# A change to a kernel

A Trainium2 kernel in raw Bass. Each change is traced through the code before it is run; then its result is given, and at the end why.

## The inputs

From the reference program:

~~~python
kernel_name = 'mk_adj_ffn_d2_adj_r2_3c74ca'
~~~

The reference program's inputs, by name, type and shape:

~~~text
x: float32 [128, 64, 128]
adj: int32 [128, 64, 64]
nodemask: float32 [128, 64]
L0_gnn_weight: float32 [3, 128, 128]
L0_gnn_w_ih: float32 [384, 128]
L0_gnn_w_hh: float32 [384, 128]
L0_gnn_b_ih: float32 [384]
L0_gnn_b_hh: float32 [384]
L0_ffn_Wg: float32 [8, 128]
L0_ffn_bg: float32 [8]
L0_ffn_W1: float32 [8, 512, 128]
L0_ffn_b1: float32 [8, 512]
L0_ffn_W2: float32 [8, 128, 512]
L0_ffn_b2: float32 [8, 128]
L1_gnn_W_fwd: float32 [128, 128]
L1_gnn_W_bwd: float32 [128, 128]
L1_gnn_W_loop: float32 [128, 128]
L1_gnn_Wg_fwd: float32 [128, 128]
L1_gnn_Wg_bwd: float32 [128, 128]
L1_gnn_Wg_loop: float32 [128, 128]
L1_gnn_b_fwd: float32 [39, 128]
L1_gnn_b_bwd: float32 [39, 128]
L1_gnn_b_loop: float32 [1, 128]
L1_gnn_bg_fwd: float32 [39, 128]
L1_gnn_bg_bwd: float32 [39, 128]
L1_gnn_bg_loop: float32 [1, 128]
L1_ffn_Wr: float32 [128, 8]
L1_ffn_br: float32 [8]
L1_ffn_ln_g: float32 [8, 128]
L1_ffn_ln_b: float32 [8, 128]
L1_ffn_W1: float32 [8, 128, 512]
L1_ffn_b1: float32 [8, 512]
L1_ffn_W2: float32 [8, 512, 128]
L1_ffn_b2: float32 [8, 128]
~~~

## The kernel

This version passes the check below. Parts that the changes do not touch are left out, as marked.

~~~python
from contextlib import ExitStack
import concourse.bass as bass
from concourse import mybir
F32 = mybir.dt.float32
F16 = mybir.dt.float16
I32 = mybir.dt.int32
ALU = mybir.AluOpType
ACT = mybir.ActivationFunctionType
AX_X = mybir.AxisListType.X
P = 128
NODES = 64
E = 8
HID = 512
CH = HID // P
LAYERS = 3
GT = 4
GW = GT * P
BLK = 512
RING = 3
RELS = 39
AS = 16.0
WS = 64.0
PS = AS * WS
EPS = 1e-5
BIG = 3.0e38
def flat(ap):
    return ap.rearrange("p a b -> p (a b)")
def wait_from(eng, sem, value):
    if not isinstance(value, int) or value > 0:
        eng.wait_ge(sem, value)
# ... lines 31 to 34 left out
def program(nc, ins, out):
    TOK = ins["x"].shape[0] * NODES
    NT = TOK // P
    NG = NT // GT
    NBLK = 2 * TOK // BLK + E - 1
    NBLK += -NBLK % RING
    PAIRS = NG // 2
# ... lines 42 to 44 left out
    with ExitStack() as ctx:
        def sb(name, shape, dt, c=ctx):
            return c.enter_context(nc.sbuf_tensor(name, shape, dt))
        slots = nc.dram_tensor("slots", [NBLK * BLK, 2 * P], F16).ap()
        results = nc.dram_tensor("results", [NBLK * BLK, P], F32).ap()
        X = sb("X", [P, NT, P], F32)
        ADJ = sb("ADJ", [P, NT, NODES], I32)
        MASK = sb("MASK", [P, NT, P], F16)
        W1 = sb("W1", [P, 2, E * HID], F16)
        W2 = sb("W2", [P, 2, E * CH * P], F16)
        ROWS = sb("ROWS", [P, NT, 2 * P], F16)
        ident = sb("ident", [P, P], F16)
        identf = sb("identf", [P, P], F32)
        before = sb("before", [P, P], F16)
        ones = sb("ones", [P, P], F16)
        ones16 = sb("ones16", [1, P], F16)
        hold = sb("hold", [P, 1], F32)
        mhalf = sb("mhalf", [P, GT], F32)
        revidx = sb("revidx", [P, E], F32)
        WHH = sb("WHH", [P, 2, 3 * P], F16)
        WIH = sb("WIH", [P, LAYERS, 2, 3 * P], F16)
# ... lines 66 to 72 stand in the diff
        S = sb("S", [P, NT, E], F32)
        prob = sb("prob", [P, 2, NT], F32)
        pos = sb("pos", [P, 2, NT], I32)
        owner = sb("owner", [P, NBLK], I32)
        general = sb("general", [P, 1], I32)
        C_B1A, C_B1B, C_LNG, C_LNB, C_IH, C_HH, C_WG = 0, 32, 64, 72, 80, 83, 86
# ... lines 79 to 85 stand in the diff
        second_weights(nc, ins, locals())
        relational(nc, ins, locals())
        route(nc, locals(), "2")
        scatter(nc, locals(), "2")
        experts(nc, locals(), "2", ACT.Gelu, C_B1B, 1)
        combine(nc, locals())
def setup(nc, ins, k):
    X, ADJ, MASK, W1, W2, ROWS = k["X"], k["ADJ"], k["MASK"], k["W1"], k["W2"], k["ROWS"]
    banks, VT, NT, NBLK = k["banks"], k["VT"], k["NT"], k["NBLK"]
    ident, identf = k["ident"], k["identf"]
    with ExitStack() as ctx:
        def sb(name, shape, dt):
            return ctx.enter_context(nc.sbuf_tensor(name, shape, dt))
        def sem(name):
            return ctx.enter_context(nc.semaphore(name))
        V = sb("V", [P, P], F32)
# ... lines 102 to 114 left out
        loaded = sem("small_loaded")
        x_loaded = sem("x_loaded")
        adj_loaded = sem("adj_loaded")
        w1_loaded, w2_loaded = sem("w1_loaded"), sem("w2_loaded")
        zeroed = sem("slots_zeroed")
# ... lines 120 to 125 stand in the diff
        slots = k["slots"]
        @block.sync
        def _(sp):
            def small(dst, src):
                sp.dma_start(dst, src).then_inc(loaded, 16)
                nsmall[0] += 16
            rows = lambda a: a.rearrange("e (c p) -> (e c) p", p=P)
# ... lines 133 to 161 left out
        def _(pool):
# ... lines 163 to 171 left out
            for m in (ident, identf):
                pool.affine_select(out=m[:, :], in_=m[:, :], compare_op=ALU.not_equal, fill=1.0, base=0,
                                   pattern=[[-1, P]], channel_multiplier=1).then_inc(consts, 1)
            pool.affine_select(out=k["before"][:, :], in_=k["before"][:, :], compare_op=ALU.is_ge, fill=1.0,
# ... lines 176 to 188 stand in the diff
            act.wait_ge(pchain, 1)
            zrows = slots.rearrange("(n p r) c -> n p (r c)", p=P, r=2)
            for n in range(zrows.shape[0]):
# ... lines 192 to 233 left out
        def _(dve):
            done = [0]
            def link(i):
                done[0] += 1
                i.then_inc(vchain, 1)
                dve.wait_ge(vchain, done[0])
# ... lines 240 to 249 left out
            dve.tensor_scalar(flat(k["gate_b"][:, :, :]), flat(gbf[:, :, :]), PS, None, ALU.mult)
            dve.wait_ge(small_ps, 1)
            dve.tensor_copy(VT[:, 0:k["NV"]], banks[0][:, 0:k["NV"]]).then_inc(small_sb, 1)
            for n in range(3):
                dve.wait_ge(small_ps, 5 + 4 * n)
# ... lines 255 to 262 stand in the diff
                dve.wait_ge(small_ps, 14 + l)
                dve.tensor_copy(prod[:, l, :], banks[l][:, 0:3 * P]).then_inc(small_sb, 1)
            dve.wait_ge(small_sb, 7)
            for l in range(LAYERS):
                split(k["WIH"][:, l, 0, :], k["WIH"][:, l, 1, :], prod[:, l, :], WS)
            for n in range(3):
                dve.wait_ge(small_ps, 17 + n)
# ... lines 270 to 275 stand in the diff
                    dve.wait_ge(t_ps, 16)
                dve.scalar_tensor_tensor(out=SPL[:, 1, :], in0=STG[:, :], scalar=WS, in1=SPL[:, 0, :],
                                         op0=ALU.mult, op1=ALU.subtract).then_inc(split_ready, 1)
def normalise(dve, k, x_of, out_of, st, mv, rstd, sems, n):
    stats_done, aggr_done, var_done, rstd_done, norm_done = sems
# ... lines 281 to 288 left out
    i.then_inc(aggr_done, 1)
    dve.wait_ge(aggr_done, n)
    dve.tensor_scalar(mv[:, :, 1], mv[:, :, 1], EPS, None, ALU.add).then_inc(var_done, 1)
    dve.wait_ge(rstd_done, n)
# ... lines 293 to 301 stand in the diff
    return buf[:, bass.ds(t, n), :]
def passes(pe, out, lhs, rhs, start, stop):
# ... lines 304 to 437 stand in the diff
                            .then_inc(n_sb, 1)
# ... lines 439 to 483 stand in the diff
                        dve.wait_ge(agg_hi, n + p + 1)
                        dve.tensor_tensor(agg[p][:, 1, :], AG[p][:, :], agg[p][:, 0, :], ALU.subtract)\
                            .then_inc(agg_lo, 1)
                    def inner(p):
                        dve.wait_ge(r_sb, n + p + 1)
                        dve.scalar_tensor_tensor(out=T[p][:, :], in0=BH[:, :], scalar=gru_b[:, 3:4], in1=R[p][:, :],
                                                 op0=ALU.add, op1=ALU.mult).then_inc(t1, 1)
# ... lines 491 to 557 stand in the diff
    with ExitStack() as ctx:
        def sb(name, shape, dt):
            return ctx.enter_context(nc.sbuf_tensor("r" + tag + name, shape, dt))
        def sem(name):
            return ctx.enter_context(nc.semaphore("r" + tag + name))
# ... lines 563 to 566 left out
        both = sb("both", [P, NT, E], F16)
# ... lines 568 to 579 left out
        block = ctx.enter_context(nc.Block())
        @block.gpsimd
        def _(pool):
            pool.iota(steps[:, :], pattern=[[1, 2 * NBLK]], base=0, channel_multiplier=0,
                      allow_small_or_imprecise_dtypes=True).then_inc(iota_done, 1)
# ... lines 585 to 587 left out
            def link(i):
                done[0] += 1
                i.then_inc(chain, 1)
                dve.wait_ge(chain, done[0])
# ... lines 592 to 644 left out
        def _(pe):
            pe.wait_ge(picked, 1)
            pe.matmul(banks[0][:, 0:NT * E], k["before"][:, :], flat(both[:, :, :]), start=True, stop=True)\
                .then_inc(ranked, 1)
            pe.matmul(banks[1][:, 0:NT * E], k["ones"][:, :], flat(both[:, :, :]), start=True, stop=True)\
                .then_inc(ranked, 1)
        @block.scalar
        def _(act):
            act.wait_ge(picked, 2)
            act.activation(prob[:, 0, :], gap[:, :], ACT.Sigmoid, scale=1 / PS)
            act.activation(prob[:, 1, :], gap[:, :], ACT.Sigmoid, scale=-1 / PS)
def scatter(nc, k, tag):
    with ExitStack() as ctx:
        sent = ctx.enter_context(nc.semaphore("sent" + tag))
        block = ctx.enter_context(nc.Block())
        @block.gpsimd
        def _(pool):
            for t in range(k["NT"]):
                for c in range(2):
# ... lines 664 to 667 left out
def experts(nc, k, tag, func, b1_col, m):
    W1, W2, VT, b2rows, owner, banks, ident = (k[n] for n in ("W1", "W2", "VT", "b2rows", "owner", "banks", "ident"))
# ... lines 670 to 672 left out
    with ExitStack() as ctx:
        def sb(name, shape, dt):
            return ctx.enter_context(nc.sbuf_tensor("e" + tag + name, shape, dt))
        def sem(name):
            return ctx.enter_context(nc.semaphore("e" + tag + name))
        ring = range(RING)
        xs = [sb(f"xs{j}", [P, GT, 2, P], F16) for j in ring]
        xT = [sb(f"xT{j}", [P, 2, BLK], F16) for j in ring]
# ... lines 681 to 685 left out
        xT_ps, xT_sb, h_ps, h_f32, h_hi, h_lo, y_ps, y_sb = (
            sem(n) for n in ("xT_ps", "xT_sb", "h_ps", "h_f32", "h_hi", "h_lo", "y_ps", "y_sb"))
        HB, TB, YB = banks[0:4], banks[4], banks[5:8]
# ... lines 689 to 698 left out
        block = ctx.enter_context(nc.Block())
# ... lines 700 to 766 left out
                def hi(c):
                    act.wait_ge(h_f32, 4 * b + c + 1)
                    act.activation(hs[j][:, 0, c, :], hf[c][:, :], ACT.Copy, scale=AS).then_inc(h_hi, 1)
# ... lines 770 to 777 left out
            def turned(b, j):
                dve.wait_ge(xT_ps, b + 1)
                wait_from(dve, h_ps, 4 * (b - RING + 1))
                dve.tensor_copy(flat(xT[j][:, :, :]), flat(TBh)).then_inc(xT_sb, 1)
            def lo(b, j, c):
                dve.wait_ge(h_hi, 4 * b + c + 1)
                dve.scalar_tensor_tensor(out=hs[j][:, 1, c, :], in0=hf[c][:, :], scalar=AS, in1=hs[j][:, 0, c, :],
                                         op0=ALU.mult, op1=ALU.subtract).then_inc(h_lo, 1)
# ... lines 786 to 800 left out
def second_weights(nc, ins, k):
    W1, W2, VT, MASK, ADJ, banks, ROWS, NT = (k[n] for n in ("W1", "W2", "VT", "MASK", "ADJ", "banks", "ROWS", "NT"))
    with ExitStack() as ctx:
        def sem(name):
            return ctx.enter_context(nc.semaphore("w_" + name))
# ... lines 806 to 811 left out
        up_loaded, down_loaded, gained, up_hi, down_hi, b_ps, chain, ones_set, counted, total, b_new = (
            sem(n) for n in ("up_loaded", "down_loaded", "gained", "up_hi", "down_hi", "b_ps", "chain",
                             "ones_set", "counted", "total", "b_new"))
        block = ctx.enter_context(nc.Block())
        @block.sync
        def _(sp):
            sp.dma_start(up.rearrange("p (e h) -> p e h", e=E),
                         ins["L1_ffn_W1"].rearrange("e d h -> d e h")).then_inc(up_loaded, 16)
            sp.dma_start(down.rearrange("p (n d) -> p n d", d=P),
                         ins["L1_ffn_W2"].rearrange("e (c p) d -> p (e c) d", p=P)).then_inc(down_loaded, 16)
# ... lines 822 to 831 stand in the diff
            act.activation(W1[:, 0, :], G[:, :], ACT.Copy, scale=WS).then_inc(up_hi, 1)
            act.wait_ge(down_loaded, 16)
            act.activation(W2[:, 0, :], down, ACT.Copy, scale=WS).then_inc(down_hi, 1)
        @block.vector
        def _(dve):
# ... lines 837 to 843 left out
            dve.tensor_scalar(few[:, :], few[:, :], 21.0, None, ALU.subtract).then_inc(chain, 1)
            dve.wait_ge(chain, 2)
            dve.tensor_tensor(few[:, :], few[:, :], few[:, :], ALU.mult).then_inc(chain, 1)
            dve.wait_ge(chain, 3)
# ... lines 848 to 853 stand in the diff
            dve.wait_ge(down_hi, 1)
            dve.scalar_tensor_tensor(out=W2[:, 1, :], in0=down, scalar=WS, in1=W2[:, 0, :],
                                     op0=ALU.mult, op1=ALU.subtract)
            dve.wait_ge(b_ps, 1)
            dve.tensor_tensor(VT[:, k["C_B1B"]:k["C_B1B"] + E * CH], VT[:, k["C_B1B"]:k["C_B1B"] + E * CH],
                              banks[0][:, 0:E * CH], ALU.add).then_inc(b_new, 1)
# ... lines 860 to 874 left out
            x = tile_of(k["X"], t0 + q)
# ... lines 876 to 882 left out
def relational(nc, ins, k):
    X, MASK, ADJ, ROWS, WREL, WGATE, S = (k[n] for n in ("X", "MASK", "ADJ", "ROWS", "WREL", "WGATE", "S"))
    ident, banks, NG, NT = k["ident"], k["banks"], k["NG"], k["NT"]
    with ExitStack() as ctx:
        def sb(name, shape, dt):
            return ctx.enter_context(nc.sbuf_tensor("c_" + name, shape, dt))
        def sem(name):
            return ctx.enter_context(nc.semaphore("c_" + name))
        two = range(2)
        G = [[sb(f"G{p}{c}", [P, GT, P], F32) for c in two] for p in two]
        norm = [sb(f"norm{p}", [P, GT, P], F32) for p in two]
        norm2 = [sb(f"norm2{p}", [P, GT, P], F32) for p in two]
        tok = [sb(f"tok{p}", [P, 2, GT, P], F16) for p in two]
        xT = [sb(f"xT{p}", [P, 2, GW], F16) for p in two]
# ... lines 897 to 899 left out
        st, mv, rstd = ([sb(f"{n}{p}", [P, GT, w], F32) for p in two] for n, w in (("st", 6), ("mv", 2), ("rs", 1)))
# ... lines 901 to 905 left out
        VG = sb("VG", [P, 2, P], F32)
        VS = sb("VS", [P, 2, 2, P], F16)
        HOT = sb("HOT", [P, 2, P], F16)
        RV = sb("RV", [P, RELS], F32)
        relrows = nc.dram_tensor("relrows", [RELS, 4 * P], F32).ap()
        gathered = [sem(f"gathered{p}") for p in two]
        half, full = sem("half"), sem("full")
        lns = [sem(n) for n in ("stats", "aggr", "var", "rstd", "norm")]
        hi_a, lo_a, a_ps, a_sb, v_ps, sg_sb, val_sb, v_hi, v_lo, rel_ps, rel_sb, x_rel = (
            sem(n) for n in ("hi_a", "lo_a", "a_ps", "a_sb", "v_ps", "sg_sb", "val_sb", "v_hi", "v_lo",
                             "rel_ps", "rel_sb", "x_rel"))
        hi_b, lo_b, b_ps, b_sb, score_ps, score, hi_c, lo_c = (
            sem(n) for n in ("hi_b", "lo_b", "b_ps", "b_sb", "score_ps", "score", "hi_c", "lo_c"))
# ... lines 919 to 921 left out
        TR, V, RL, SC, GB = banks[0:2], banks[2:4], banks[4:6], banks[6], banks[7]
        TRh = [b[:, :].bitcast(F16).rearrange("p (s n) -> p s n", s=2) for b in TR]
# ... lines 924 to 928 left out
        block = ctx.enter_context(nc.Block())
# ... lines 930 to 1042 left out
            def hi(p, src, done, v, done_hi):
                act.wait_ge(done, v)
                act.activation(flat(tok[p][:, 0, :, :]), flat(src[p][:, :, :]), ACT.Copy, scale=AS).then_inc(done_hi, 1)
# ... lines 1046 to 1084 left out
            def lo(out, src, in1):
                return dve.scalar_tensor_tensor(out=out, in0=src, scalar=AS, in1=in1, op0=ALU.mult, op1=ALU.subtract)
# ... lines 1087 to 1168 left out
def combine(nc, k):
    NG, X = k["NG"], k["X"]
    RG = 4
    with ExitStack() as ctx:
        def sem(name):
            return ctx.enter_context(nc.semaphore("d_" + name))
        G = [[ctx.enter_context(nc.sbuf_tensor(f"d_G{p}{c}", [P, GT, P], F32)) for c in range(2)] for p in range(RG)]
        gathered = [sem(f"gathered{p}") for p in range(RG)]
        half, full, stored = sem("half"), sem("full"), sem("stored")
        block = ctx.enter_context(nc.Block())
        @block.gpsimd
        def _(pool):
            for g in range(NG):
                if g >= RG:
                    pool.wait_ge(full, g - RG + 1)
# ... lines 1184 to 1187 left out
        def _(dve):
# ... lines 1189 to 1195 left out
        def _(sp):
            def group(g):
                sp.wait_ge(full, g + 1)
                sp.dma_start(k["out_v"][:, bass.ds(GT * g, GT), :], tiles_of(X, GT * g, GT)).then_inc(stored, 16)
            turns(sp, NG, group)
            sp.wait_ge(stored, 16 * NG)
# ... lines 1202 to 1208 left out
    arrays, args = {}, {}
# ... lines 1210 to 1214 left out
        args[name] = nc.dram_tensor(f"in_{name}_dram", a.shape, _mybir.dt.from_np(a.dtype), kind="ExternalInput").ap()
    shape = inputs["x"].shape
# ... lines 1217 to 1220 left out
~~~

## The check

Each version is built for the chip and then run in the instruction-level simulator with its race detector on. The run must end, and the outputs must be finite and agree with the reference within bounds. A version can fail by a data race, a semaphore race, a deadlock, NaN or inf, wrong values, a read of memory that it has not written, or a refusal by the build. The simulator fills memory that was never written with NaN and refuses most reads of bytes that still belong to an earlier tile.

## Change 1, to the kernel above

~~~diff
--- before.py
+++ after.py
@@ -66,7 +66,7 @@
         WREL = sb("WREL", [P, 3, 2, 2 * P], F16)
         WGATE = sb("WGATE", [P, 2, 2, E], F16)
         VT = sb("VT", [P, 96], F32)
-        gru_b = sb("gru_b", [P, 4], F32)
+        gru_b = sb("gru_b", [P, 5], F32)
         b2rows = sb("b2rows", [1, 2, 2, E * P], F16)
         relbias = sb("relbias", [1, 2, 2 * P], F16)
         gate_b = sb("gate_b", [P, 2, E], F32)
@@ -79,7 +79,9 @@
         NV = C_WG + E
         banks = [ctx.enter_context(nc.psum_tensor(f"bank{i}", [P, 512], F32)) for i in range(8)]
         setup(nc, ins, locals())
+        first_norm(nc, locals())
         gated_graph(nc, locals())
+        router(nc, locals())
         route(nc, locals(), "1")
         scatter(nc, locals(), "1")
         experts(nc, locals(), "1", ACT.Relu, C_B1A, 0)
@@ -120,6 +122,7 @@
         consts = sem("consts")
         pchain, vchain, achain = sem("pool_chain"), sem("dve_chain"), sem("act_chain")
         small_ps, small_sb = sem("small_ps"), sem("small_sb")
+        mask_zero = sem("mask_zero")
         split_ready, t_ps, t_sb = sem("split_ready"), sem("t_ps"), sem("t_sb")
         nsmall = [0]
         block = ctx.enter_context(nc.Block())
@@ -176,13 +179,7 @@
                                base=0, pattern=[[-1, P]], channel_multiplier=1).then_inc(consts, 1)
             for e in range(E):
                 pool.memset(k["revidx"][:, e:e + 1], float(E - e)).then_inc(pchain, 1)
-            pool.memset(MASK[:, :, :], 0.0).then_inc(pchain, 1)
-            pool.wait_ge(adj_loaded, 16)
-            pool.wait_ge(pchain, 5 + E)
-            pool.tensor_scalar(MASK[0:NODES, :, 0:NODES], ADJ[0:NODES, :, :], 0, 0, ALU.is_equal, ALU.is_equal)\
-                .then_inc(pchain, 1)
-            pool.wait_ge(pchain, 6 + E)
-            pool.tensor_scalar(MASK[NODES:P, :, NODES:P], ADJ[NODES:P, :, :], 0, 0, ALU.is_equal, ALU.is_equal)
+            pool.memset(MASK[:, :, :], 0.0).then_inc(mask_zero, 1)
         @block.scalar
         def _(act):
             act.dma_start(ADJ[:, :, :], k["adj_v"]).then_inc(adj_loaded, 16)
@@ -255,8 +252,9 @@
                 dve.tensor_copy(flat(ST[:, 4 * n:4 * n + 4, :]), banks[1 + n][:, :]).then_inc(small_sb, 1)
             dve.wait_ge(small_sb, 4)
             dve.tensor_tensor(k["gru_b"][:, 0:2], VT[:, k["C_IH"]:k["C_IH"] + 2], VT[:, k["C_HH"]:k["C_HH"] + 2], ALU.add)
-            dve.tensor_copy(k["gru_b"][:, 2:3], VT[:, k["C_IH"] + 2:k["C_IH"] + 3])
             dve.tensor_scalar(k["gru_b"][:, 3:4], VT[:, k["C_HH"] + 2:k["C_HH"] + 3], PS, None, ALU.mult)
+            link(dve.tensor_copy(k["gru_b"][:, 2:3], VT[:, k["C_IH"] + 2:k["C_IH"] + 3]))
+            dve.tensor_scalar(k["gru_b"][:, 4:5], k["gru_b"][:, 1:2], -1.0, None, ALU.mult)
             split(k["WGATE"][:, 0, 0, :], k["WGATE"][:, 0, 1, :], VT[:, k["C_WG"]:k["C_WG"] + E], WS)
             split(k["WHH"][:, 0, :], k["WHH"][:, 1, :], flat(ST[:, 3:6, :]), WS)
             for l in range(LAYERS):
@@ -270,6 +268,11 @@
                 link(dve.tensor_copy(prod[:, 3 + n, P:2 * P], banks[n][:, 0:P]))
                 link(dve.tensor_copy(prod[:, 3 + n, 0:P], banks[n][:, P:2 * P]))
                 split(k["WREL"][:, n, 0, :], k["WREL"][:, n, 1, :], prod[:, 3 + n, 0:2 * P], WS)
+            dve.wait_ge(adj_loaded, 16)
+            dve.wait_ge(mask_zero, 1)
+            for h in range(2):
+                part = slice(h * NODES, (h + 1) * NODES)
+                dve.tensor_scalar(MASK[part, :, part], ADJ[part, :, :], 0, None, ALU.not_equal)
             for m in range(2):
                 dve.wait_ge(split_ready, 1 + 2 * m)
                 if m:
@@ -293,9 +296,6 @@
     for q in range(GT):
         i = dve.tensor_scalar(out_of(q), x_of(q), mv[:, q, 0:1], rstd[:, q:q + 1], ALU.subtract, ALU.mult)
     i.then_inc(norm_done, 1)
-def root(pool, k, mv, rstd, sems, n):
-    pool.wait_ge(sems[2], n)
-    pool.tensor_tensor(rstd[:, :], mv[:, :, 1], k["mhalf"][:, :], ALU.pow).then_inc(sems[3], 1)
 def tile_of(buf, t):
     return flat(buf[:, bass.ds(t, 1), :])
 def tiles_of(buf, t, n):
@@ -304,134 +304,197 @@
     pe.matmul(out, lhs(0), rhs(0), start=start, stop=False, skip_group_check=True)
     pe.matmul(out, lhs(0), rhs(1), start=False, stop=False, skip_group_check=True)
     return pe.matmul(out, lhs(1), rhs(0), start=False, stop=stop, skip_group_check=True)
+def part_norm(dve, k, x_of, st, mv, sems, n):
+    stats_done, aggr_done, var_done = sems[0:3]
+    dve.memset(k["hold"][:, :], 0.0)
+    for q in range(GT):
+        i = dve.bn_stats(st[:, q, :], x_of(q))
+    i.then_inc(stats_done, 1)
+    dve.wait_ge(stats_done, n)
+    dve.memset(k["hold"][:, :], 0.0)
+    for q in range(GT):
+        i = dve.bn_aggr(mv[:, q, :], st[:, q, :])
+    i.then_inc(aggr_done, 1)
+    dve.wait_ge(aggr_done, n)
+    dve.tensor_scalar(mv[:, :, 1], mv[:, :, 1], EPS, None, ALU.add).then_inc(var_done, 1)
+def root(pool, k, mv, rstd, sems, n):
+    pool.wait_ge(sems[2], n)
+    pool.tensor_tensor(rstd[:, :], mv[:, :, 1], k["mhalf"][:, :], ALU.pow).then_inc(sems[3], 1)
+def finish_norm(dve, x_of, out_of, mv, rstd, sems, n):
+    dve.wait_ge(sems[3], n)
+    for q in range(GT):
+        i = dve.tensor_scalar(out_of(q), x_of(q), mv[:, q, 0:1], rstd[:, q:q + 1], ALU.subtract, ALU.mult)
+    i.then_inc(sems[4], 1)
+def lo_part(dve, out, src, hi):
+    return dve.scalar_tensor_tensor(out=out, in0=src, scalar=AS, in1=hi, op0=ALU.mult, op1=ALU.subtract)
+def staggered(eng, n, ring, stages):
+    deepest = max(d for d, _ in stages)
+    first = -(-(deepest + ring) // ring)
+    def step(s, j):
+        for d, do in stages:
+            if not isinstance(s, int) or 0 <= s - d < n:
+                do(s - d, (j - d) % ring)
+    for s in range(min(first * ring, n + deepest)):
+        step(s, s % ring)
+    if first < n // ring:
+        with eng.Fori(first, n // ring) as i:
+            for j in range(ring):
+                step(ring * i + j, j)
+    for s in range(max(first, n // ring) * ring, n + deepest):
+        step(s, s % ring)
+def first_norm(nc, k):
+    X, ROWS, NG = k["X"], k["ROWS"], k["NG"]
+    with ExitStack() as ctx:
+        def sb(name, shape):
+            return [ctx.enter_context(nc.sbuf_tensor(f"n_{name}{p}", shape, F32)) for p in range(2)]
+        norm, st, mv, rstd = sb("norm", [P, GT, P]), sb("st", [P, GT, 6]), sb("mv", [P, GT, 2]), sb("rstd", [P, GT])
+        lns = [ctx.enter_context(nc.semaphore("n_" + n)) for n in ("stats", "aggr", "var", "rstd", "norm")]
+        hi, lo = (ctx.enter_context(nc.semaphore("n_" + n)) for n in ("hi", "lo"))
+        block = ctx.enter_context(nc.Block())
+        @block.vector
+        def _(dve):
+            def stats(g, p):
+                part_norm(dve, k, lambda q: tile_of(X, GT * g + q), st[p], mv[p], lns, g + 1)
+            def norms(g, p):
+                wait_from(dve, hi, g - 1)
+                finish_norm(dve, lambda q: tile_of(X, GT * g + q), lambda q: norm[p][:, q, :], mv[p], rstd[p], lns, g + 1)
+            def los(g, p):
+                dve.wait_ge(hi, g + 1)
+                rows = tiles_of(ROWS, GT * g, GT)
+                lo_part(dve, rows[:, :, P:2 * P], norm[p][:, :, :], rows[:, :, 0:P]).then_inc(lo, 1)
+            staggered(dve, NG, 2, [(0, stats), (2, los), (1, norms)])
+        @block.scalar
+        def _(act):
+            def his(g, p):
+                act.wait_ge(lns[4], g + 1)
+                act.activation(tiles_of(ROWS, GT * g, GT)[:, :, 0:P], norm[p][:, :, :], ACT.Copy, scale=AS).then_inc(hi, 1)
+            staggered(act, NG, 2, [(0, his)])
+        @block.gpsimd
+        def _(pool):
+            staggered(pool, NG, 2, [(0, lambda g, p: root(pool, k, mv[p], rstd[p], lns, g + 1))])
 def gated_graph(nc, k):
-    X, MASK, ROWS, WHH, WIH, WGATE = k["X"], k["MASK"], k["ROWS"], k["WHH"], k["WIH"], k["WGATE"]
-    ident, gru_b, S, gate_b, banks, PAIRS = k["ident"], k["gru_b"], k["S"], k["gate_b"], k["banks"], k["PAIRS"]
+    X, MASK, ROWS, WHH, WIH = k["X"], k["MASK"], k["ROWS"], k["WHH"], k["WIH"]
+    ident, gru_b, banks, PAIRS = k["ident"], k["gru_b"], k["banks"], k["PAIRS"]
     with ExitStack() as ctx:
         def sb(name, shape, dt):
             return ctx.enter_context(nc.sbuf_tensor(name, shape, dt))
         def sem(name):
             return ctx.enter_context(nc.semaphore("a_" + name))
         two = range(2)
-        norm = [sb(f"a_norm{p}", [P, GT, P], F32) for p in two]
         tok = [sb(f"a_tok{p}", [P, 2, GT, P], F16) for p in two]
         hT = [sb(f"a_hT{p}", [P, 2, GW], F16) for p in two]
         H = [sb(f"a_H{p}", [P, GW], F32) for p in two]
         agg = [sb(f"a_agg{p}", [P, 2, GW], F16) for p in two]
         R = [sb(f"a_R{p}", [P, GW], F32) for p in two]
         Z = [sb(f"a_Z{p}", [P, GW], F32) for p in two]
+        Y = [sb(f"a_Y{p}", [P, GW], F32) for p in two]
         N = [sb(f"a_N{p}", [P, GW], F32) for p in two]
         T = [sb(f"a_T{p}", [P, GW], F32) for p in two]
-        st = [sb(f"a_st{p}", [P, GT, 6], F32) for p in two]
-        mv = [sb(f"a_mv{p}", [P, GT, 2], F32) for p in two]
-        rstd = [sb(f"a_rstd{p}", [P, GT], F32) for p in two]
-        lns = [sem(n) for n in ("stats", "aggr", "var", "rstd", "norm")]
-        hi0, lo0, in_ps, hT_sb, H_sb = (sem(n) for n in ("hi0", "lo0", "in_ps", "hT_sb", "H_sb"))
-        x_half, x_new, hi1, lo1, rows_ps, rowsT, score_ps, score, rows_kept = (
-            sem(n) for n in ("x_half", "x_new", "hi1", "lo1", "rows_ps", "rowsT", "score_ps", "score", "rows_kept"))
-        agg_ps, agg_hi, agg_lo, hn_ps, r_ps, z_ps, n_ps, r_sb, z_sb = (
-            sem(n) for n in ("agg_ps", "agg_hi", "agg_lo", "hn_ps", "r_ps", "z_ps", "n_ps", "r_sb", "z_sb"))
-        t1, t2, n_sb, d_sb, e_sb, h_new, h_hi, h_lo, tok_ps, tok_sb = (
-            sem(n) for n in ("t1", "t2", "n_sb", "d_sb", "e_sb", "h_new", "h_hi", "h_lo", "tok_ps", "tok_sb"))
+        start_ps, start_hi, start_lo, start_H, end_ps, x_half, x_new = (
+            sem(n) for n in ("start_ps", "start_hi", "start_lo", "start_H", "end_ps", "x_half", "x_new"))
+        agg_ps, agg_hi, agg_lo, r_ps, z_ps, n_ps, r_sb, z_sb, y_sb = (
+            sem(n) for n in ("agg_ps", "agg_hi", "agg_lo", "r_ps", "z_ps", "n_ps", "r_sb", "z_sb", "y_sb"))
+        t1, t2, n_sb, u_sb, zh_sb, h_new, h_hi, h_lo = (
+            sem(n) for n in ("t1", "t2", "n_sb", "u_sb", "zh_sb", "h_new", "h_hi", "h_lo"))
+        tok_ps, tok_sb = sem("tok_ps"), sem("tok_sb")
         AG, TR = banks[0:2], banks[2:4]
         BR, BZ, BH, BN = banks[4:8]
-        TRh = [b[:, :].bitcast(F16).rearrange("p (s n) -> p s n", s=2) for b in TR]
+        halves = lambda b: b[:, :].bitcast(F16).rearrange("p (s n) -> p s n", s=2)
+        TRh, AGh = [halves(b) for b in TR], [halves(b) for b in AG]
         block = ctx.enter_context(nc.Block())
         @block.tensor
         def _(pe):
             def h_parts(n, p):
                 wait_from(pe, r_sb, n)
                 passes(pe, BR[:, :], lambda s: WHH[:, s, 0:P], lambda s: hT[p][:, s, :], True, False)
-                wait_from(pe, z_sb, n)
+                wait_from(pe, y_sb, n)
                 passes(pe, BZ[:, :], lambda s: WHH[:, s, P:2 * P], lambda s: hT[p][:, s, :], True, False)
                 wait_from(pe, t1, n)
-                passes(pe, BH[:, :], lambda s: WHH[:, s, 2 * P:], lambda s: hT[p][:, s, :], True, True)\
-                    .then_inc(hn_ps, 1)
+                passes(pe, BH[:, :], lambda s: WHH[:, s, 2 * P:], lambda s: hT[p][:, s, :], True, True)
             def agg_parts(n, l, p):
                 pe.wait_ge(agg_lo, n + 1)
                 passes(pe, BR[:, :], lambda s: WIH[:, l, s, 0:P], lambda s: agg[p][:, s, :], False, True)\
                     .then_inc(r_ps, 1)
-                passes(pe, BZ[:, :], lambda s: WIH[:, l, s, P:2 * P], lambda s: agg[p][:, s, :], False, True)\
-                    .then_inc(z_ps, 1)
                 wait_from(pe, t2, n)
                 passes(pe, BN[:, :], lambda s: WIH[:, l, s, 2 * P:], lambda s: agg[p][:, s, :], True, True)\
                     .then_inc(n_ps, 1)
-            def aggregate(n, g, p):
+                passes(pe, BZ[:, :], lambda s: WIH[:, l, s, P:2 * P], lambda s: agg[p][:, s, :], False, True)\
+                    .then_inc(z_ps, 1)
+            def aggregate(g, l, p):
                 for q in range(GT):
                     for s in range(2):
-                        i = pe.matmul(AG[p][:, q * P:(q + 1) * P], tok[p][:, s, q, :], tile_of(MASK, 4 * g + q),
+                        h = tok[p][:, s, q, :] if l else tile_of(ROWS, GT * g + q)[:, s * P:(s + 1) * P]
+                        i = pe.matmul(AG[p][:, q * P:(q + 1) * P], h, tile_of(MASK, GT * g + q),
                                       start=(q == 0 and s == 0), stop=(s == 1), skip_group_check=True)
                 i.then_inc(agg_ps, 1)
-            def turn_over(dst, src):
+            def turn_over(dst, p):
                 for s in range(2):
                     for q in range(GT):
-                        i = pe.transpose(dst[:, s, q * P:(q + 1) * P], src(s, q), ident[:, :])
+                        i = pe.transpose(dst[:, s, q * P:(q + 1) * P], hT[p][:, s, q * P:(q + 1) * P], ident[:, :])
                 return i
+            def start(g, p):
+                for q in range(GT):
+                    for s in range(2):
+                        i = pe.matmul(TR[p][:, q * P:(q + 1) * P], tile_of(ROWS, GT * g + q)[:, s * P:(s + 1) * P],
+                                      ident[:, :], start=(q == 0 and s == 0), stop=(s == 1), skip_group_check=True)
+                i.then_inc(start_ps, 1)
+            def end(it, p):
+                pe.wait_ge(h_lo, 6 * it + 5 + p)
+                turn_over(AGh[p], p).then_inc(end_ps, 1)
             def pair(it):
-                for p in two:
-                    g = 2 * it + p
-                    pe.wait_ge(lo0, g + 1)
-                    wait_from(pe, rowsT, g - 1)
-                    turn_over(TRh[p], lambda s, q: tok[p][:, s, q, :]).then_inc(in_ps, 1)
                 for l in range(LAYERS):
+                    n = 6 * it + 2 * l
                     for p in two:
-                        n, g = 6 * it + 2 * l + p, 2 * it + p
+                        g = 2 * it + p
                         if l:
-                            pe.wait_ge(h_lo, n - 1)
-                            wait_from(pe, tok_sb, 4 * it + 2 * (l - 2) + p + 1 if l == 2 else 0)
-                            turn_over(TRh[p], lambda s, q: hT[p][:, s, q * P:(q + 1) * P]).then_inc(tok_ps, 1)
+                            pe.wait_ge(h_lo, n + p - 1)
+                            turn_over(TRh[p], p).then_inc(tok_ps, 1)
                         else:
-                            pe.wait_ge(hT_sb, g + 1)
-                            pe.wait_ge(H_sb, g + 1)
+                            if not isinstance(it, int) or it > 0:
+                                end(it - 1, p)
+                            start(g, p)
                         if p == 0:
-                            h_parts(n, p)
+                            if l == 0:
+                                pe.wait_ge(start_lo, g + 1)
+                            h_parts(n, 0)
                         if l:
                             pe.wait_ge(tok_sb, 4 * it + 2 * (l - 1) + p + 1)
-                        aggregate(n, g, p)
-                    n = 6 * it + 2 * l
+                        else:
+                            wait_from(pe, x_new, g - 1)
+                        aggregate(g, l, p)
                     agg_parts(n, l, 0)
+                    if l == 0:
+                        pe.wait_ge(start_lo, 2 * it + 2)
                     h_parts(n + 1, 1)
                     agg_parts(n + 1, l, 1)
-                for p in two:
-                    g = 2 * it + p
-                    pe.wait_ge(h_lo, 6 * it + 5 + p)
-                    turn_over(TRh[p], lambda s, q: hT[p][:, s, q * P:(q + 1) * P]).then_inc(tok_ps, 1)
-                for p in two:
-                    g = 2 * it + p
-                    pe.wait_ge(lo1, g + 1)
-                    turn_over(TRh[p], lambda s, q: tok[p][:, s, q, :]).then_inc(rows_ps, 1)
-                for p in two:
-                    g = 2 * it + p
-                    pe.wait_ge(rowsT, g + 1)
-                    for q in range(GT):
-                        i = passes(pe, AG[p][:, q * E:(q + 1) * E], lambda s: hT[p][:, s, q * P:(q + 1) * P],
-                                   lambda s: WGATE[:, 0, s, :], q == 0, True)
-                    i.then_inc(score_ps, 1)
             turns(pe, PAIRS, pair)
+            for p in two:
+                end(PAIRS - 1, p)
         @block.scalar
         def _(act):
             def pair(it):
-                for p in two:
-                    act.wait_ge(lns[4], 4 * it + p + 1)
-                    if p is not None:
-                        wait_from(act, rows_kept, 2 * it + p - 1)
-                    act.activation(flat(tok[p][:, 0, :, :]), flat(norm[p][:, :, :]), ACT.Copy, scale=AS)\
-                        .then_inc(hi0, 1)
-                for p in two:
-                    act.wait_ge(in_ps, 2 * it + p + 1)
-                    act.activation(flat(hT[p][:, :, :]), flat(TRh[p]), ACT.Copy).then_inc(hT_sb, 1)
                 for l in range(LAYERS):
                     n = 6 * it + 2 * l
+                    def begin(p):
+                        act.wait_ge(start_ps, 2 * it + p + 1)
+                        act.activation(hT[p][:, 0, :], TR[p][:, :], ACT.Copy).then_inc(start_hi, 1)
+                        act.activation(H[p][:, :], TR[p][:, :], ACT.Copy).then_inc(start_H, 1)
+                    def back(p):
+                        act.wait_ge(tok_ps, 4 * it + 2 * (l - 1) + p + 1)
+                        act.activation(tok[p][:, :, :, :].rearrange("p s q d -> p (s q d)"), flat(TRh[p]),
+                                       ACT.Copy).then_inc(tok_sb, 1)
                     def agg_part(p):
                         act.wait_ge(agg_ps, n + p + 1)
                         act.activation(agg[p][:, 0, :], AG[p][:, :], ACT.Copy).then_inc(agg_hi, 1)
-                    def r_z(p):
+                    def gates(p):
                         act.wait_ge(r_ps, n + p + 1)
                         act.activation(R[p][:, :], BR[:, :], ACT.Sigmoid, bias=gru_b[:, 0:1], scale=1 / PS)\
                             .then_inc(r_sb, 1)
                         act.wait_ge(z_ps, n + p + 1)
                         act.activation(Z[p][:, :], BZ[:, :], ACT.Sigmoid, bias=gru_b[:, 1:2], scale=1 / PS)\
                             .then_inc(z_sb, 1)
+                        act.activation(Y[p][:, :], BZ[:, :], ACT.Sigmoid, bias=gru_b[:, 4:5], scale=-1 / PS)\
+                            .then_inc(y_sb, 1)
                     def new(p):
                         act.wait_ge(t2, n + p + 1)
                         act.activation(N[p][:, :], T[p][:, :], ACT.Tanh, bias=gru_b[:, 2:3], scale=1 / PS)\
@@ -439,45 +502,32 @@
                     def hi(p):
                         act.wait_ge(h_new, n + p + 1)
                         act.activation(hT[p][:, 0, :], H[p][:, :], ACT.Copy).then_inc(h_hi, 1)
-                    def back(p):
-                        if l < LAYERS - 1:
-                            act.wait_ge(tok_ps, 6 * it + 2 * l + p + 1)
-                            act.activation(tok[p][:, :, :, :].rearrange("p s q d -> p (s q d)"), flat(TRh[p]),
-                                           ACT.Copy).then_inc(tok_sb, 1)
+                    (back if l else begin)(0)
                     agg_part(0)
+                    (back if l else begin)(1)
                     agg_part(1)
-                    r_z(0)
+                    gates(0)
                     new(0)
                     hi(0)
-                    r_z(1)
+                    gates(1)
                     new(1)
-                    back(0)
-                    hi(1)
-                    back(1)
-                for p in two:
-                    act.wait_ge(lns[4], 4 * it + p + 3)
-                    act.activation(flat(tok[p][:, 0, :, :]), flat(norm[p][:, :, :]), ACT.Copy, scale=AS)\
-                        .then_inc(hi1, 1)
-                for p in two:
-                    act.wait_ge(rows_ps, 2 * it + p + 1)
-                    act.activation(flat(hT[p][:, :, :]), flat(TRh[p]), ACT.Copy).then_inc(rowsT, 1)
+                    if l == LAYERS - 1:
+                        hi(1)
+                    else:
+                        hi(1)
             turns(act, PAIRS, pair)
         @block.vector
         def _(dve):
-            def lo_part(p):
-                return dve.scalar_tensor_tensor(out=flat(tok[p][:, 1, :, :]), in0=flat(norm[p][:, :, :]), scalar=AS,
-                                                in1=flat(tok[p][:, 0, :, :]), op0=ALU.mult, op1=ALU.subtract)
+            def end(it, p):
+                g = 2 * it + p
+                xg = flat(tiles_of(X, GT * g, GT))
+                dve.wait_ge(end_ps, g + 1)
+                dve.scalar_tensor_tensor(out=T[p][:, :], in0=AGh[p][:, 0, :], scalar=1 / AS, in1=xg,
+                                         op0=ALU.mult, op1=ALU.add).then_inc(x_half, 1)
+                dve.wait_ge(x_half, g + 1)
+                dve.scalar_tensor_tensor(out=xg, in0=AGh[p][:, 1, :], scalar=1 / AS, in1=T[p][:, :],
+                                         op0=ALU.mult, op1=ALU.add).then_inc(x_new, 1)
             def pair(it):
-                for p in two:
-                    g = 2 * it + p
-                    normalise(dve, k, lambda q: tile_of(X, 4 * g + q), lambda q: norm[p][:, q, :],
-                              st[p], mv[p], rstd[p], lns, 4 * it + p + 1)
-                for p in two:
-                    dve.wait_ge(hi0, 2 * it + p + 1)
-                    lo_part(p).then_inc(lo0, 1)
-                for p in two:
-                    dve.wait_ge(hT_sb, 2 * it + p + 1)
-                    dve.tensor_tensor(H[p][:, :], TRh[p][:, 1, :], hT[p][:, 0, :], ALU.add).then_inc(H_sb, 1)
                 for l in range(LAYERS):
                     n = 6 * it + 2 * l
                     def agg_part(p):
@@ -491,67 +541,109 @@
                         dve.wait_ge(n_ps, n + p + 1)
                         dve.wait_ge(t1, n + p + 1)
                         dve.tensor_tensor(T[p][:, :], T[p][:, :], BN[:, :], ALU.add).then_inc(t2, 1)
-                    def diff(p):
+                    def state(p):
                         dve.wait_ge(n_sb, n + p + 1)
-                        dve.scalar_tensor_tensor(out=T[p][:, :], in0=N[p][:, :], scalar=-AS, in1=H[p][:, :],
-                                                 op0=ALU.mult, op1=ALU.add).then_inc(d_sb, 1)
-                    def state(p):
-                        dve.wait_ge(e_sb, n + p + 1)
-                        dve.scalar_tensor_tensor(out=H[p][:, :], in0=N[p][:, :], scalar=AS, in1=T[p][:, :],
-                                                 op0=ALU.mult, op1=ALU.add).then_inc(h_new, 1)
-                    agg_part(0)
-                    agg_part(1)
+                        dve.wait_ge(y_sb, n + p + 1)
+                        dve.scalar_tensor_tensor(out=T[p][:, :], in0=N[p][:, :], scalar=AS, in1=Y[p][:, :],
+                                                 op0=ALU.mult, op1=ALU.mult).then_inc(u_sb, 1)
+                        dve.wait_ge(zh_sb, n + p + 1)
+                        dve.wait_ge(u_sb, n + p + 1)
+                        dve.tensor_tensor(H[p][:, :], T[p][:, :], Z[p][:, :], ALU.add).then_inc(h_new, 1)
+                    def lo(p):
+                        dve.wait_ge(h_hi, n + p + 1)
+                        dve.tensor_tensor(hT[p][:, 1, :], H[p][:, :], hT[p][:, 0, :], ALU.subtract).then_inc(h_lo, 1)
+                    def begin(p):
+                        if not isinstance(it, int) or it > 0:
+                            end(it - 1, p)
+                        dve.wait_ge(start_hi, 2 * it + p + 1)
+                        dve.tensor_tensor(hT[p][:, 1, :], TR[p][:, :], hT[p][:, 0, :], ALU.subtract)\
+                            .then_inc(start_lo, 1)
+                    for p in two:
+                        if l == 0:
+                            begin(p)
+                        agg_part(p)
                     inner(0)
-                    diff(0)
                     state(0)
                     inner(1)
-                    diff(1)
+                    lo(0)
                     state(1)
-                for p in two:
-                    g = 2 * it + p
-                    xg = flat(tiles_of(X, 4 * g, GT))
-                    dve.wait_ge(tok_ps, 6 * it + 5 + p)
-                    dve.scalar_tensor_tensor(out=flat(norm[p][:, :, :]), in0=TRh[p][:, 0, :], scalar=1 / AS, in1=xg,
-                                             op0=ALU.mult, op1=ALU.add).then_inc(x_half, 1)
-                    dve.wait_ge(x_half, g + 1)
-                    dve.scalar_tensor_tensor(out=xg, in0=TRh[p][:, 1, :], scalar=1 / AS,
-                                             in1=flat(norm[p][:, :, :]), op0=ALU.mult, op1=ALU.add).then_inc(x_new, 1)
-                for p in two:
-                    g = 2 * it + p
-                    dve.wait_ge(x_new, g + 1)
-                    normalise(dve, k, lambda q: tile_of(X, 4 * g + q), lambda q: norm[p][:, q, :],
-                              st[p], mv[p], rstd[p], lns, 4 * it + p + 3)
-                for p in two:
-                    dve.wait_ge(hi1, 2 * it + p + 1)
-                    lo_part(p).then_inc(lo1, 1)
-                for p in two:
-                    g = 2 * it + p
-                    dve.wait_ge(score_ps, g + 1)
-                    dve.tensor_tensor(tiles_of(S, 4 * g, GT), AG[p][:, 0:GT * E].rearrange("p (q e) -> p q e", e=E),
-                                      gate_b[:, 0:1, :].to_broadcast([P, GT, E]), ALU.add).then_inc(score, 1)
+                    lo(1)
             turns(dve, PAIRS, pair)
+            for p in two:
+                end(PAIRS - 1, p)
         @block.gpsimd
         def _(pool):
             def pair(it):
-                for p in two:
-                    root(pool, k, mv[p], rstd[p], lns, 4 * it + p + 1)
                 for l in range(LAYERS):
                     for p in two:
                         n = 6 * it + 2 * l + p
-                        pool.wait_ge(d_sb, n + 1)
-                        pool.tensor_tensor(T[p][:, :], Z[p][:, :], T[p][:, :], ALU.mult).then_inc(e_sb, 1)
-                        pool.wait_ge(h_hi, n + 1)
-                        pool.tensor_tensor(hT[p][:, 1, :], H[p][:, :], hT[p][:, 0, :], ALU.subtract)\
-                            .then_inc(h_lo, 1)
-                for p in two:
-                    root(pool, k, mv[p], rstd[p], lns, 4 * it + p + 3)
-                for p in two:
-                    g = 2 * it + p
-                    pool.wait_ge(lo1, g + 1)
-                    for s in range(2):
-                        i = pool.tensor_copy(tiles_of(ROWS, 4 * g, GT)[:, :, s * P:(s + 1) * P], tok[p][:, s, :, :])
-                    i.then_inc(rows_kept, 1)
+                        if l == 0:
+                            pool.wait_ge(start_H, 2 * it + p + 1)
+                        pool.wait_ge(z_sb, n + 1)
+                        pool.tensor_tensor(Z[p][:, :], Z[p][:, :], H[p][:, :], ALU.mult).then_inc(zh_sb, 1)
             turns(pool, PAIRS, pair)
+def router(nc, k):
+    X, ROWS, S, WGATE, NG, ident, banks = k["X"], k["ROWS"], k["S"], k["WGATE"], k["NG"], k["ident"], k["banks"]
+    with ExitStack() as ctx:
+        def sb(name, shape, dt=F32):
+            return [ctx.enter_context(nc.sbuf_tensor(f"s_{name}{p}", shape, dt)) for p in range(2)]
+        def sem(name):
+            return ctx.enter_context(nc.semaphore("s_" + name))
+        norm, st, mv, rstd = sb("norm", [P, GT, P]), sb("st", [P, GT, 6]), sb("mv", [P, GT, 2]), sb("rstd", [P, GT])
+        xT = sb("xT", [P, 2, GW], F16)
+        lns = [sem(n) for n in ("stats", "aggr", "var", "rstd", "norm")]
+        hi, lo, t_ps, hi_T, lo_T, s_ps, score = (sem(n) for n in ("hi", "lo", "t_ps", "hi_T", "lo_T", "s_ps", "score"))
+        TB, SC = banks[0:4], banks[4:6]
+        block = ctx.enter_context(nc.Block())
+        @block.vector
+        def _(dve):
+            def stats(g, p):
+                part_norm(dve, k, lambda q: tile_of(X, GT * g + q), st[p], mv[p], lns, g + 1)
+            def norms(g, p):
+                wait_from(dve, hi, g - 1)
+                finish_norm(dve, lambda q: tile_of(X, GT * g + q), lambda q: norm[p][:, q, :], mv[p], rstd[p], lns, g + 1)
+            def los(g, p):
+                dve.wait_ge(hi, g + 1)
+                rows = tiles_of(ROWS, GT * g, GT)
+                lo_part(dve, rows[:, :, P:2 * P], norm[p][:, :, :], rows[:, :, 0:P]).then_inc(lo, 1)
+            def scores(g, p):
+                dve.wait_ge(s_ps, g + 1)
+                dve.tensor_tensor(tiles_of(S, GT * g, GT), SC[p][:, 0:GT * E].rearrange("p (q e) -> p q e", e=E),
+                                  k["gate_b"][:, 0:1, :].to_broadcast([P, GT, E]), ALU.add).then_inc(score, 1)
+            staggered(dve, NG, 2, [(0, stats), (2, los), (4, scores), (1, norms)])
+        @block.scalar
+        def _(act):
+            def his(g, p):
+                act.wait_ge(lns[4], g + 1)
+                act.activation(tiles_of(ROWS, GT * g, GT)[:, :, 0:P], norm[p][:, :, :], ACT.Copy, scale=AS).then_inc(hi, 1)
+            def turned(g, p):
+                act.wait_ge(t_ps, g + 1)
+                wait_from(act, s_ps, g - 1)
+                for s in range(2):
+                    act.activation(xT[p][:, s, :], TB[2 * p + s][:, :], ACT.Copy).then_inc(hi_T, 1)
+            staggered(act, NG, 2, [(2, turned), (0, his)])
+        @block.tensor
+        def _(pe):
+            def turn(g, p):
+                pe.wait_ge(lo, g + 1)
+                wait_from(pe, hi_T, 2 * (g - 1))
+                for s in range(2):
+                    for q in range(GT):
+                        i = pe.matmul(TB[2 * p + s][:, q * P:(q + 1) * P],
+                                      tile_of(ROWS, GT * g + q)[:, s * P:(s + 1) * P], ident[:, :],
+                                      start=(q == 0), stop=True, skip_group_check=True)
+                i.then_inc(t_ps, 1)
+            def scores(g, p):
+                pe.wait_ge(hi_T, 2 * (g + 1))
+                wait_from(pe, score, g - 1)
+                for q in range(GT):
+                    i = passes(pe, SC[p][:, q * E:(q + 1) * E], lambda s: xT[p][:, s, q * P:(q + 1) * P],
+                               lambda s: WGATE[:, 0, s, :], q == 0, True)
+                i.then_inc(s_ps, 1)
+            staggered(pe, NG, 2, [(0, turn), (1, scores)])
+        @block.gpsimd
+        def _(pool):
+            staggered(pool, NG, 2, [(0, lambda g, p: root(pool, k, mv[p], rstd[p], lns, g + 1))])
 def route(nc, k, tag):
     S, prob, pos, owner, revidx, banks = k["S"], k["prob"], k["pos"], k["owner"], k["revidx"], k["banks"]
     NT, NBLK = k["NT"], k["NBLK"]
@@ -822,10 +914,6 @@
         @block.gpsimd
         def _(pool):
             pool.memset(onesf[:, :], 1.0).then_inc(ones_set, 1)
-            pool.wait_ge(ones_set, 1)
-            pool.tensor_scalar(MASK[0:NODES, :, 0:NODES], ADJ[0:NODES, :, :], 1, None, ALU.is_equal).then_inc(ones_set, 1)
-            pool.wait_ge(ones_set, 2)
-            pool.tensor_scalar(MASK[NODES:P, :, NODES:P], ADJ[NODES:P, :, :], 1, None, ALU.is_equal)
         @block.scalar
         def _(act):
             act.wait_ge(gained, 1)
@@ -848,6 +936,9 @@
             dve.tensor_scalar(few[:, :], few[:, :], 400.0, None, ALU.is_lt).then_inc(chain, 1)
             dve.wait_ge(chain, 4)
             dve.tensor_reduce(cnt[:, :], few[:, :], AX_X, ALU.add).then_inc(counted, 1)
+            for h in range(2):
+                part = slice(h * NODES, (h + 1) * NODES)
+                dve.tensor_scalar(MASK[part, :, part], ADJ[part, :, :], 1, None, ALU.is_equal)
             dve.wait_ge(up_hi, 1)
             dve.scalar_tensor_tensor(out=W1[:, 1, :], in0=G[:, :], scalar=WS, in1=W1[:, 0, :],
                                      op0=ALU.mult, op1=ALU.subtract)
~~~

### Trace

1. Hunks in order.
- `gru_b` grows from [P,4] to [P,5].
- New phases `first_norm` and `router` surround `gated_graph`.
- New semaphore `mask_zero`. The `MASK` fill moves from GpSimd to VectorE, in setup and in `second_weights`.
- Setup VectorE: reordered `gru_b` writes, a `link`, and a new write of column 4.
- `root` moves. New helpers: `part_norm`, `finish_norm`, `lo_part`, `staggered`.
- `gated_graph` is rewritten: tile `Y`, semaphores `start_*`, `end_ps`, `y_sb`, `u_sb`, `zh_sb`; `AGh` views of banks 0-1; `TR` banks 2-3; `hn_ps` removed.
- `router`: banks 0-3 as `TB`, banks 4-5 as `SC`, tile `xT`.

2. Setup, `gru_b`. Column 1 comes from `dve.tensor_tensor(k["gru_b"][:, 0:2], ...)`, which has no increment. Column 4 reads it. Between them stands `link(dve.tensor_copy(...[:, 2:3]...))`, which waits for a later instruction on the same queue. The Trainium skill, "PSUM — Partial Sum Buffer", gives VectorE and ScalarE queues as strict FIFO and says an attached increment fires on completion. The link closes the read.

3. Setup, `MASK`. The memset increments `mask_zero`, and VectorE waits `adj_loaded` 16 and `mask_zero` 1 before filling. The removed `pchain` waits were 5+E and 6+E. The printed remaining wait is `act.wait_ge(pchain, 1)`, still reachable; other `pchain` waits are left out. Each `tensor_scalar` has one int32 SBUF input, with input and output on the same partitions, a legal VectorE form.

4. `staggered` with ring 2 and deepest 2: `first` = 2, so steps 0-3 are static and the loop covers s = 2i+j. The slot is `(j-d)%2`, the parity of g. In `first_norm`, step s runs stats(s), los(s-2), norms(s-1).
- norms(g) waits `hi >= g-1`, so ScalarE has read `norm[p]` for g-2. VectorE's own read los(g-2) sits at step g, before stats(g+1) with its `stats_done` waits, and norms(g) sits at step g+1.
- `root(g)` overwrites `rstd[p]` after `var >= g+1`. norms(g-2) is at step g-1, ahead of stats(g).
- stats(g) rewrites `mv[p]`, which root(g-2) read. norms(g-2) waited `rstd >= g-1`, which closes it.
- los(0) needs `hi >= 1`, which needs norms(0) from step 1, so nothing blocks.

5. `start` and `begin`, it=0, p=0. TensorE writes `TR[0]` (bank 2) and raises `start_ps` to 1. ScalarE runs:
- `act.activation(hT[p][:, 0, :], TR[p][:, :], ACT.Copy).then_inc(start_hi, 1)`
- `act.activation(H[p][:, :], TR[p][:, :], ACT.Copy).then_inc(start_H, 1)`

VectorE runs `dve.wait_ge(start_hi, 2 * it + p + 1)` and then `dve.tensor_tensor(hT[p][:, 1, :], TR[p][:, :], hT[p][:, 0, :], ALU.subtract)`. Does anything separate the second ScalarE read of bank 2 from the VectorE read? `start_hi` = 1 releases VectorE just as ScalarE begins its second read. VectorE never waits `start_H`; only GpSimd does. ScalarE's second activation has no wait on `start_lo`. Both cover all 128 partitions and 512 columns of bank 2.

6. The Trainium skill, "PSUM — Partial Sum Buffer", states that two engines on one bank and quadrant at once raise a collision, a ScalarE read against a VectorE read included. The old code ordered the same pair: its VectorE read of `TRh[p]` waited `hT_sb`, raised by ScalarE's only read. The new pair is unordered on every trip, first at it=0, l=0, p=0. This is a PSUM bank conflict.

7. Other uses of `TR`.
- At l=1, `turn_over(TRh[p], p)` follows `h_lo >= n+p-1` = 1+p. That follows `hi(p)` on ScalarE and lo(p) on VectorE, both after their `begin` reads.
- At l=2, TensorE has already waited `tok_sb >= 4it+p+1` at l=1, so back(p) is finished.
- `start` at it=1 follows the l=2 wait `tok_sb >= 3+p`.
- Counts: `tok_ps` gains 4 per pair, and the waits at it=1 run 5..8, which matches.

8. `AG` banks.
- `end(it-1,p)` on TensorE waits `h_lo >= 6(it-1)+5+p`. The l=2 reads of `AG[p]` were covered by `agg_lo` in `agg_parts`.
- VectorE's `end` reads `AGh` after `end_ps >= g+1`. `aggregate` at l=0, it=1 waits `x_new >= g-1` = 1+p, the increments of g=0 and g=1.
- At l>0 the overwrite follows the earlier `agg_lo` wait. ScalarE's single read and VectorE's read are separated by `agg_hi`.

9. Gate banks.
- `BH` lost `hn_ps`. `inner` waits `r_sb`, which follows `r_ps`, raised by a later matmul; matmuls complete in program order.
- `BZ` is read twice by ScalarE, and the next writer waits `y_sb >= n`, the last read.
- While VectorE reads `BN` after `n_ps`, TensorE writes `BZ`, a different bank.
- `h_parts(n+1,1)` waits `y_sb >= n+1`. That needs `z_ps` from `agg_parts(n,l,0)`, already issued, so no cycle forms.

10. SBUF state.
- `Z[p] *= H[p]` on GpSimd follows `z_sb` and, at l=0, `start_H`. At l>0, `z_sb` follows `hi(p)` of the earlier layer on ScalarE, which waited `h_new`.
- `state` writes `H` after `zh_sb`.
- `begin` overwrites `hT[p][:,0]` after `start_ps`, which follows the `end` transposes that read it.
- The update is 16·N·(1−z) + z·H, with 1−z = sigmoid(−(a+b)) through `scale=-1 / PS` and the negated bias in column 4. It equals the old form.
- VectorE's `end` writes `T[p]`, which state(p) read. `end_ps` follows `h_lo`, and lo(p) follows state(p).

11. `router`. ScalarE step s runs turned(s-2), then his(s). turned(0) needs `lo >= 1` from VectorE step 2, and los(0) needs his(0) from step 0.
- turn(2) waits `hi_T >= 2`, both copies of g=0 out of `TB[0:2]`.
- turned(2) waits `s_ps >= 1` before rewriting `xT[0]`.
- TensorE scores(2) waits `score >= 1`. VectorE scores(0) sits at step 4 after los(2) and needs only `s_ps >= 1`.
- With deepest 4, `first` = 3. If NG//2 is below 3, the tail starts at 6, after static steps 0-5, so no step repeats.
- Each `TB` bank has one reader engine.

12. Space cannot be totalled, since several allocations are left out. In `gated_graph`, `Y` replaces `norm` at the same 2 KiB per slot, and the new phases free their tiles on exit.

13. Weighing. Setup and `first_norm` close on printed waits, and the traced counts give no deadlock and no value change. The first open fault is the one in steps 5-6. ScalarE's copy into `H[p]` and VectorE's subtraction both read bank 2 with nothing between them, on every schedule, in the first pair. The remaining doubt is whether the detector counts two reads as a bank conflict; the Trainium skill does not say how the simulator treats them. The forecast is a failure by PSUM bank conflict.

Verdict before the run: it fails with a data race (chance of passing: 27 in 100).

### Result

The version failed with a data race.

~~~text
PsumBankConflict: PSUM bank conflict (core 0): DVE READ(bank2) and the earlier Activation READ(bank2) both use PSUM bank 2, partitions 0-31, and nothing orders them: the earlier instruction is Activation instruction #131 and engine DVE is only synchronized with Activation instructions through #130.
Prior Instruction I-1629 : ACT Activation out=[dt.float32@a_H0_set:[[512, 128], [1, 512]]] in=[dt.float32@bank2_set:[[512, 128], [1, 512]], 0, 1, 0] func=ActivationFunctionType.Copy  update:S[a_start_H]++1
Current Instruction I-1827 : DVE TensorTensor wait:S[a_start_hi]>=1 out=[dt.float16@a_hT0_set+512:[[1024, 128], [1, 512]]] in=[dt.float32@bank2_set:[[512, 128], [1, 512]], dt.float16@a_hT0_set:[[1024, 128], [1, 512]]] op=AluOpType.subtract  update:S[a_start_lo]++1
  Fi
~~~

## Trying a fix

Step 5 found it: Activation #131 copies `TR[0]`, bank 2, into `a_H0_set`, while DVE I-1827 is synchronised only through #130 by `a_start_hi` and reads bank 2 too. VectorE's `begin` must also wait for `start_H`. The message is cut after `Fi`.

~~~diff
--- before.py
+++ after.py
@@ -557,4 +557,5 @@
                             end(it - 1, p)
                         dve.wait_ge(start_hi, 2 * it + p + 1)
+                        dve.wait_ge(start_H, 2 * it + p + 1)
                         dve.tensor_tensor(hT[p][:, 1, :], TR[p][:, :], hT[p][:, 0, :], ALU.subtract)\
                             .then_inc(start_lo, 1)
~~~

`start_H` rises once per `begin`, as `start_hi` does, so the threshold `2 * it + p + 1` matches on every trip. ScalarE's second copy waits for nothing from VectorE, so no cycle forms. Both slots and banks 2 and 3 are covered. The other printed two-engine bank reads, of `AG[p]`, are separated by `agg_hi`. The remaining risk is a fault in the later `router` or in `MASK` against left-out lines; a pass is likelier than not. Chance of passing: 80 in 100.

The patched version stopped with an error in the simulator.

~~~text
RuntimeError: Attempt to wait on semaphore #115 e2y_sb but uncleared and last updated by t_sb
~~~

### A second try, on top of the first

The run shows that the bank fault is gone and that another one, hidden behind it, now shows. `e2y_sb`, the last `experts` semaphore printed, received #115, last updated as `t_sb`, the last of setup, and never cleared. Leaving the stack frees `t_sb` first, so likely the allocator has run through its unused numbers and begun on freed ones. Change 1 raises the total: setup 15 to 16, and the old `gated_graph` 38 to 7 in `first_norm`, 26 in `gated_graph` and 12 in `router`. That is 61 against 53. A repair has to take back 8. `router` never uses `lo_T`, and its `lns`, `hi` and `lo` repeat the seven of `first_norm`. Dropping `lo_T` and sharing those seven, with `router` counting on from `NG`, gives the old total.

~~~diff
--- before.py
+++ after.py
@@ -80,4 +80,6 @@
         banks = [ctx.enter_context(nc.psum_tensor(f"bank{i}", [P, 512], F32)) for i in range(8)]
         setup(nc, ins, locals())
+        norm_sems = [ctx.enter_context(nc.semaphore("n_" + n))
+                     for n in ("stats", "aggr", "var", "rstd", "norm", "hi", "lo")]
         first_norm(nc, locals())
         gated_graph(nc, locals())
@@ -349,6 +351,6 @@
             return [ctx.enter_context(nc.sbuf_tensor(f"n_{name}{p}", shape, F32)) for p in range(2)]
         norm, st, mv, rstd = sb("norm", [P, GT, P]), sb("st", [P, GT, 6]), sb("mv", [P, GT, 2]), sb("rstd", [P, GT])
-        lns = [ctx.enter_context(nc.semaphore("n_" + n)) for n in ("stats", "aggr", "var", "rstd", "norm")]
-        hi, lo = (ctx.enter_context(nc.semaphore("n_" + n)) for n in ("hi", "lo"))
+        lns = k["norm_sems"][0:5]
+        hi, lo = k["norm_sems"][5:7]
         block = ctx.enter_context(nc.Block())
         @block.vector
@@ -593,6 +595,7 @@
         norm, st, mv, rstd = sb("norm", [P, GT, P]), sb("st", [P, GT, 6]), sb("mv", [P, GT, 2]), sb("rstd", [P, GT])
         xT = sb("xT", [P, 2, GW], F16)
-        lns = [sem(n) for n in ("stats", "aggr", "var", "rstd", "norm")]
-        hi, lo, t_ps, hi_T, lo_T, s_ps, score = (sem(n) for n in ("hi", "lo", "t_ps", "hi_T", "lo_T", "s_ps", "score"))
+        lns = k["norm_sems"][0:5]
+        hi, lo = k["norm_sems"][5:7]
+        t_ps, hi_T, s_ps, score = (sem(n) for n in ("t_ps", "hi_T", "s_ps", "score"))
         TB, SC = banks[0:4], banks[4:6]
         block = ctx.enter_context(nc.Block())
@@ -600,10 +603,11 @@
         def _(dve):
             def stats(g, p):
-                part_norm(dve, k, lambda q: tile_of(X, GT * g + q), st[p], mv[p], lns, g + 1)
+                part_norm(dve, k, lambda q: tile_of(X, GT * g + q), st[p], mv[p], lns, g + NG + 1)
             def norms(g, p):
-                wait_from(dve, hi, g - 1)
-                finish_norm(dve, lambda q: tile_of(X, GT * g + q), lambda q: norm[p][:, q, :], mv[p], rstd[p], lns, g + 1)
+                wait_from(dve, hi, g + NG - 1)
+                finish_norm(dve, lambda q: tile_of(X, GT * g + q), lambda q: norm[p][:, q, :], mv[p], rstd[p], lns,
+                            g + NG + 1)
             def los(g, p):
-                dve.wait_ge(hi, g + 1)
+                dve.wait_ge(hi, g + NG + 1)
                 rows = tiles_of(ROWS, GT * g, GT)
                 lo_part(dve, rows[:, :, P:2 * P], norm[p][:, :, :], rows[:, :, 0:P]).then_inc(lo, 1)
@@ -616,5 +620,5 @@
         def _(act):
             def his(g, p):
-                act.wait_ge(lns[4], g + 1)
+                act.wait_ge(lns[4], g + NG + 1)
                 act.activation(tiles_of(ROWS, GT * g, GT)[:, :, 0:P], norm[p][:, :, :], ACT.Copy, scale=AS).then_inc(hi, 1)
             def turned(g, p):
@@ -627,5 +631,5 @@
         def _(pe):
             def turn(g, p):
-                pe.wait_ge(lo, g + 1)
+                pe.wait_ge(lo, g + NG + 1)
                 wait_from(pe, hi_T, 2 * (g - 1))
                 for s in range(2):
@@ -645,5 +649,5 @@
         @block.gpsimd
         def _(pool):
-            staggered(pool, NG, 2, [(0, lambda g, p: root(pool, k, mv[p], rstd[p], lns, g + 1))])
+            staggered(pool, NG, 2, [(0, lambda g, p: root(pool, k, mv[p], rstd[p], lns, g + NG + 1))])
 def route(nc, k, tag):
     S, prob, pos, owner, revidx, banks = k["S"], k["prob"], k["pos"], k["owner"], k["revidx"], k["banks"]
~~~

`first_norm` leaves each shared semaphore at `NG`, and every `router` wait on one gains `NG`, so the same increments satisfy it as before. `wait_from` now waits for `NG - 1` or `NG` at first, which already stands. The total is that of the passing kernel: 16, 7, 26 and 4 make 53. The risks are the inferred order of reuse, holding seven semaphores to the end, and a later fault still hidden; a pass is likely. Chance of passing: 85 in 100.

The patched version passed the check.

The pass confirms that the bank conflict is gone and that sharing seven semaphores and dropping `lo_T` ends the stale wait; it was not run on a chip. The order of reuse is inferred, and the totals of 61 and 53 count only the semaphores in the printed lines of the changed phases. "A repair has to take back 8" is too strong: by the message the number was "uncleared", so clearing the numbers before they are reused would also do. Both faults are cured. VectorE's subtraction gives up its overlap with the copy into `H[p]`. The first try's "must also wait for `start_H`" is too strong: making the copy into `H[p]` before the one raising `start_hi` would also do. The wait on `start_hi` is now redundant.

## Why change 1 failed

Two engines may not use one PSUM bank and quadrant at once, even when both only read: the message and the Trainium skill, "PSUM — Partial Sum Buffer", agree. By that page the chip raises a collision error and colliding readers mostly get wrong data, so a chip would be harmed too; not run on one. Before the change ScalarE read `TRh[p]` once there, and that read raised `hT_sb`, for which VectorE waited.

The second fault has its own rule: a semaphore number given out again keeps the count that its last user left, unless it is cleared, and waits that count from 0 can then pass early. The kernel before the change passed without meeting such a wait; the change asked for eight more. Likely the allocator gives out unused numbers first, which no printed line shows.

The trace in hindsight. Steps 5 and 6 decided the first stop, naming the pair, the bank and the semaphore value. The doubt in step 13, whether two reads count as a bank conflict, is settled: they do. Step 3 rested partly on left-out `pchain` waits and step 12 on left-out allocations, both declared; the passing run raised nothing against either. Later trips of `gated_graph` and `router` (steps 7-11) ran to the end in the patched version, with `router`'s waits shifted by `NG`.

The trace named no second fault, and there was one. Step 1 listed new semaphores and step 12 weighed tile space, but no step totalled the semaphores over the phases. That fault lay behind the first and showed only once the bank conflict was mended.

To carry over. When a change makes one engine read a PSUM bank twice and another engine read it too, check that both of those reads are ordered against the second engine's, for instance by its wait on the increment of the last of them; a wait on the first alone leaves the last one open. Reads by two engines on one bank and quadrant collide when nothing orders them. When it adds semaphores, total them over all phases, since a reused number may not start at zero.
